# A change to a kernel

A Trainium2 kernel in raw Bass. Each change is traced through the code before it is run; then its result is given, and at the end why.

## The inputs

The reference program's inputs, by name, type and shape:

~~~text
x: float32 [3125, 128]
src: int32 [100000]
dst: int32 [100000]
edge_attr_16: float32 [100000, 16]
edge_attr_6: float32 [100000, 6]
L0_gnn_W: float32 [128, 128]
L0_gnn_a: float32 [4, 80]
L1_gnn_W_neigh: float32 [128, 128]
L1_gnn_b_neigh: float32 [128]
L1_gnn_W_self: float32 [128, 128]
L1_gnn_b_self: float32 [128]
L2_gnn_Wg: float32 [128, 128]
L2_gnn_Ws: float32 [128, 128]
L2_gnn_bg: float32 [128]
L2_gnn_W1: float32 [128, 512]
L2_gnn_b1: float32 [512]
L2_gnn_W2: float32 [512, 512]
L2_gnn_b2: float32 [512]
L2_gnn_W3: float32 [512, 128]
L2_gnn_b3: float32 [128]
L3_gnn_W: float32 [128, 128]
L3_gnn_b: float32 [128]
L3_gnn_We: float32 [6, 128]
L3_gnn_be: float32 [128]
~~~

## The kernel

This version passes the check below. Parts that the changes do not touch are left out, as marked.

~~~python
import concourse.bass as bass
from concourse import mybir
from contextlib import ExitStack
FP32 = mybir.dt.float32
BF16 = mybir.dt.bfloat16
FP16 = mybir.dt.float16
I32 = mybir.dt.int32
ALU = mybir.AluOpType
ACT = mybir.ActivationFunctionType
AX = mybir.AxisListType.X
ds = bass.ds
N = 3125
E = 100000
F = 128
# ... lines 15 to 18 left out
TS = 96
NT = -(-N // TS)
LAST = N - TS * (NT - 1)
NPAD = NT * TS
EP, EC = 125, 800
# ... lines 24 to 36 stand in the diff
E6C = 3 * EF3
OCOL = TS + E6C
HCOL = 64
FAR = 20000.0
# ... lines 41 to 47 left out
class Steps:
    def __init__(self, eng, sem):
        self.eng, self.sem, self.n, self.at = eng, sem, 0, 0
    def done(self, ins):
        ins.then_inc(self.sem, 1)
        self.n += 1
    def wait(self):
        self.eng.wait_ge(self.sem, self.at + self.n)
    def __call__(self, ins):
        self.done(ins)
        self.wait()
def gnn_stack(nc, x, src, dst, ea16, ea6, W0, a0, Wn, bn, Wsf, bs, Wg, Ws, bg, W1, b1, W2, b2, W3, b3, W4, b4, We, be, out):
    ctx = ExitStack()
    with ctx:
        def sb(name, shape, dt=FP32):
            return ctx.enter_context(nc.sbuf_tensor(name, shape, dt))
        def sem(name):
            return ctx.enter_context(nc.semaphore(name))
# ... lines 66 to 68 left out
        records = dram("records", [CH * NC, W])
        counts = dram("counts", [NT, TS, DW], FP16)
        arenaA = sb("arenaA", [128, NC * W])
        arenaB = sb("arenaB", [128, EC * W])
        arenaC = sb("arenaC", [128, 6 * EC + 500])
        ident = sb("ident", [128, 128])
        identb = sb("identb", [128, 128], BF16)
        ones = sb("ones", [128, 128])
# ... lines 77 to 85 stand in the diff
        xT, esum = arenaD[:, 0:NPAD], arenaD[:, NPAD:2 * NPAD]
        w0s = sb("w0s", [F, F])
        w0T = sb("w0T", [F, F])
        ablk = sb("ablk", [F, 2 * HEADS])
        edgeblk = sb("edgeblk", [128, 8 * HEADS])
        wcat = sb("wcat", [F, F + 2 * HEADS])
        wnT = sb("wnT", [F, F])
        wsT = sb("wsT", [F, F])
        wgs = sb("wgs", [F, 2, F])
        w4s = sb("w4s", [F, F])
        wext = sb("wext", [128, F])
        brow1 = sb("brow1", [2, F])
        brow3 = sb("brow3", [1, F])
# ... lines 99 to 107 stand in the diff
        smalls = sb("smalls", [128, 2, 48])
        ea16s = arenaA[0:EP, 0:EC * EF0]
        rec = arenaB[0:EP, :].rearrange("p (c w) -> p c w", w=W)
# ... lines 111 to 118 stand in the diff
        HE = EC // 2 * EF3
        ysflat = ys[:, :, :].rearrange("p t f -> p (t f)")
        e6h = [ysflat[0:EP, 0:HE], esum[0:EP, 0:HE]]
        TP = 3
        TT = NT // TP
        tpiece = ysflat[0:TS, HE:HE + TT * TW].rearrange("p (t w) -> p t w", w=TW)
        SP_ = 24
# ... lines 126 to 138 stand in the diff
        zerow = arenaC[:, 6 * EC - BANK:6 * EC]
        lut = arenaD[0:TS, 2 * NPAD - NC * 6:2 * NPAD].bitcast(BF16).rearrange("p (c h) -> p c h", h=12)
        o = 0
        stat = arenaC[:, o:o + UN * GR * 64].bitcast(BF16).rearrange("p (s f) -> p s f", f=128); o += UN * GR * 64
        statf = arenaC[:, o:o + UN * GR * TS].rearrange("p (s f) -> p s f", f=TS); o += UN * GR * TS
# ... lines 144 to 158 left out
        BW = BT * TS
# ... lines 160 to 163 left out
        acc = [ctx.enter_context(nc.psum_tensor(f"acc{b}", [128, BANK], FP32)) for b in range(8)]
        psT = acc[7][0:TS, 0:256].bitcast(BF16).rearrange("p (j e) -> p j e", j=GR)
        psS = acc[7][:, 256:256 + GR * HEADS * 3]
        ld_ends, ld_x, ld_e16, ld_e6, ld_w, ld_w2, ld_w3 = (
            sem(n) for n in ("ld_ends", "ld_x", "ld_e16", "ld_e6", "ld_w", "ld_w2", "ld_w3"))
        pool_step, pool_passed, consts, sent_done, e6_split = (sem(n) for n in ("pool_step", "pool_passed", "consts", "sent_done", "e6_split"))
        prep_in, prep_out = sem("prep_in"), sem("prep_out")
# ... lines 171 to 185 stand in the diff
        xh_ready, halves_ready, xT_in, xT_ready = (sem(n) for n in ("xh_ready", "halves_ready", "xT_in", "xT_ready"))
        tile_used, neigh_out, deg_in, deg_out = (sem(n) for n in ("tile_used", "neigh_out", "deg_in", "deg_out"))
        blk_ready, blk_used, out_done = sem("blk_ready"), sem("blk_used"), sem("out_done")
        mlp_in, mlp_out = sem("mlp_in"), sem("mlp_out")
        TURNS = NG // UN
        block = ctx.enter_context(nc.Block())
        @block.sync
        def _(sp):
            for lo, hi in ((0, 112), (112, EP)):
                sp.dma_start(srci[lo:hi, :], src.rearrange("(p c) -> p c", p=EP)[lo:hi, :]).then_inc(ld_ends, 16)
                sp.dma_start(dsti[lo:hi, :], dst.rearrange("(p c) -> p c", p=EP)[lo:hi, :]).then_inc(ld_ends, 16)
            sp.wait_ge(consts, 1)
            sp.dma_start(xs[0:TS, 0:NT - 1, :], x[0:TS * (NT - 1), :].rearrange("(t p) f -> p t f", p=TS)).then_inc(ld_x, 16)
            sp.dma_start(xs[0:LAST, NT - 1, :], x[TS * (NT - 1):N, :]).then_inc(ld_x, 16)
            sp.dma_start(w0s[:, :], W0).then_inc(ld_w, 16)
# ... lines 201 to 204 left out
            for j in range(8):
                sp.dma_start(edgeblk[EF0 * j:EF0 * j + EF0, HEADS * j:HEADS * j + HEADS],
                             a0[:, 2 * HF:2 * HF + EF0].rearrange("h d -> d h"), allow_slow_non_contiguous=True).then_inc(ld_w, 16)
            for lo, hi in ((0, 112), (112, EP)):
                sp.dma_start(ea16s[lo:hi, :], ea16.rearrange("(p c) d -> p (c d)", p=EP)[lo:hi, :]).then_inc(ld_e16, 16)
                for k in range(2):
                    sp.dma_start(e6h[k][lo:hi, :],
                                 ea6.rearrange("(p c) d -> p (c d)", p=EP)[lo:hi, k * HE:(k + 1) * HE]).then_inc(ld_e6, 16)
            for k in range(SP_):
                sp.dma_start(records.rearrange("(p c) w -> p c w", c=NC)[:, k * (NC // SP_):(k + 1) * (NC // SP_), :],
                             sent).then_inc(sent_done, 16)
            for to, frm in ((wnT[:, :], Wn), (wsT[:, :], Wsf),
                            (wgs[:, 0, :], Wg), (wgs[:, 1, :], Ws), (w4s[:, :], W4),
                            (brow1[0:1, :], bn.rearrange("(a f) -> a f", a=1)),
                            (brow1[1:2, :], bs.rearrange("(a f) -> a f", a=1)),
                            (brow3[0:1, :], b3.rearrange("(a f) -> a f", a=1)),
                            (bcol[:, 0:1], bg.rearrange("(p a) -> p a", a=1)),
# ... lines 222 to 227 left out
                sp.dma_start(to, frm, allow_slow_non_contiguous=True).then_inc(ld_w2, 16)
            for k in range(TP):
                sp.wait_ge(piece_ready, k + 1)
                sp.dma_start(table[k * TT * TS:(k + 1) * TT * TS, :].rearrange("(t p) f -> p t f", p=TS),
                             tpiece).then_inc(piece_done, 16)
# ... lines 233 to 245 stand in the diff
                sp.dma_start(to, frm).then_inc(ld_w3, 16)
            for lay in range(3):
                if lay:
                    sp.wait_ge(tile_used, NT * lay)
                sp.dma_start(ring0, counts[0, :, :]).then_inc(count_in[AR], 16)
                for s in range(AR):
                    sp.dma_start(ring[:, s, :], counts[1 + s, :, :]).then_inc(count_in[s], 16)
                with sp.Fori(1, (NT - 1) // AR) as i:
                    for s in range(AR):
                        sp.wait_ge(tile_used, i * AR + (NT * lay + 2 + s - AR))
                        sp.dma_start(ring[:, s, :],
                                     counts[ds(i * AR + (1 + s), 1), :, :].rearrange("t p d -> p (t d)")).then_inc(count_in[s], 16)
            sp.wait_ge(x_ready, 4)
            sp.dma_start(out[0:TS * (NT - 1), :].rearrange("(t p) f -> p t f", p=TS), xs[0:TS, 0:NT - 1, :]).then_inc(out_done, 16)
            sp.dma_start(out[TS * (NT - 1):N, :], xs[0:LAST, NT - 1, :]).then_inc(out_done, 16)
            sp.wait_ge(out_done, 32)
        @block.gpsimd
        def _(pool):
# ... lines 264 to 270 left out
            nc.gpsimd.memset(zerob[:, :], 0.0).then_inc(consts, 1)
            step.done(nc.gpsimd.memset(ones[:, :], 1.0))
            step.done(nc.gpsimd.memset(ident[:, :], 0.0))
            step.done(nc.gpsimd.memset(degsel[:, :], 0.0))
            step(nc.gpsimd.memset(tril[:, :], 1.0))
            step.done(nc.gpsimd.affine_select(out=tril[:, :], in_=tril[:, :], compare_op=ALU.is_gt, fill=0.0,
# ... lines 277 to 288 stand in the diff
            pool.sem_inc(consts, 1)
            pool.wait_ge(ld_e6, 64)
            for k in range(2):
                e = e6h[k].rearrange("p (c d) -> p c d", d=EF3)
                to = recb[:, k * (EC // 2):(k + 1) * (EC // 2), :]
                for part in range(3):
                    at = 2 * R_E6 + EF3 * part
                    step(nc.gpsimd.tensor_copy(to[:, :, at:at + EF3], e))
# ... lines 297 to 311 stand in the diff
                    pool.sem_inc(pool_passed, 1)
                    for s in range(HALF):
# ... lines 314 to 325 stand in the diff
                c0 = i * SLOTS + k * GR
                step(nc.gpsimd.tensor_copy(
                    rowid[:, k * GR:(k + 1) * GR],
                    recs[:, ds(c0, GR), R_DST:R_DST + 1].rearrange("p c w -> p (c w)").bitcast(I32)))
                pool.sem_inc(pool_passed, 1)
# ... lines 331 to 336 left out
            with pool.Fori(1, TURNS) as i:
                step.at = i * UN - UN
                for k in range(UN):
                    pool.wait_ge(msg_ready, i * UN + (k + 1 - UN))
                    gather(i, k)
        @block.tensor
        def _(pe):
            pe.wait_ge(consts, 2)
            pe.wait_ge(ld_w, 16 * (1 + 2 * HEADS + 8))
            nc.tensor.transpose(acc[0][:, 0:F], w0s[:, :], ident[:, :]).then_inc(prep_in, 1)
# ... lines 347 to 349 left out
            nc.tensor.transpose(acc[2][:, 0:F], wnT[:, :], ident[:, :]).then_inc(prep_in, 1)
            nc.tensor.transpose(acc[3][:, 0:F], wsT[:, :], ident[:, :]).then_inc(prep_in, 1)
            pe.wait_ge(prep_out, 4)
            pe.wait_ge(ld_x, 32)
            def turn_x(q, first):
                if q == 8:
                    pe.wait_ge(xT_ready, first + 1)
# ... lines 357 to 362 left out
            for t in range(NT):
                if t >= 4:
                    pe.wait_ge(prep_out, 4 + t - 3)
# ... lines 366 to 373 stand in the diff
                    last = nc.tensor.transpose(acc[5][:, k * EP:(k + 1) * EP], ein[:, k * 128:(k + 1) * 128], ident[0:EP, 0:EP])
                last.then_inc(eT_in, 1)
                pe.wait_ge(eT_out, i + 1)
                for k in range(4):
                    last = nc.tensor.matmul(acc[6][0:EP, k * 32:(k + 1) * 32], eT[:, k * EP:(k + 1) * EP], edgeblk[:, :],
# ... lines 379 to 382 left out
            pe.wait_ge(lut_in, 1)
# ... lines 384 to 386 left out
            last.then_inc(lut_pe, 1)
            pe.wait_ge(lut_act, 1)
            for k in range(24):
                if k >= 4:
                    pe.wait_ge(lut_act, k - 2)
                nc.tensor.matmul(acc[k % 4][0:TS, 0:NC // 2], s3T[:, k // 2, :], inTile[:, (k % 2) * (NC // 2):(k % 2 + 1) * (NC // 2)],
                                 start=True, stop=True).then_inc(lut_pe, 1)
            pe.wait_ge(lut_act, 25)
            pe.wait_ge(el_out, EC // 32)
            pe.wait_ge(prep_out, 4 + NT)
            pe.wait_ge(offs_read, 1)
            pe.wait_ge(zero_ready, 1)
            for b in range(7):
                last = nc.tensor.matmul(acc[b][:, :], zerob[:, :], zerow[:, :].bitcast(BF16)[:, 0:BANK], start=True, stop=False, skip_group_check=True)
            def turn_stat(i, k):
                pe.wait_ge(stat_ready, i * UN + k + 1)
                if not (isinstance(i, int) and i * UN + k == 0):
                    pe.wait_ge(looked, i * UN + k)
                for j in range(GR):
                    last = nc.tensor.transpose(psT[:, j, :], stat[:, (k % UN) * GR + j, 0:TS], identb[:, :])
                last.then_inc(turned, 1)
            def look_up(i, k):
                pe.wait_ge(dT_ready, i * UN + k + 1)
                for j in range(GR):
                    c = (i * UN + k) * GR + j
# ... lines 412 to 439 stand in the diff
            turn(0)
            with pe.Fori(1, TURNS - 1) as i:
                turn(i)
            turn(TURNS - 1, last=True)
            for lay in range(3):
# ... lines 445 to 458 left out
                def count_tile(k, tile, start):
                    for h, half in enumerate((xh, xl)):
                        for b, (at, n) in enumerate(DB):
                            last = nc.tensor.matmul(acc[b][:, 0:n], half[:, ds(k, 1), :].rearrange("p t f -> p (t f)"),
                                                    tile[:, at:at + n], start=start and h == 0, stop=False,
                                                    skip_group_check=True)
# ... lines 465 to 472 left out
                for q in range(NB):
                    tiles = range(q * BT, min(NT, q * BT + BT))
                    n = len(tiles) * TS
                    cols = slice(q * BW, q * BW + n)
                    if lay == 1:
                        at = 9 * q
# ... lines 479 to 515 left out
        def _(act):
# ... lines 517 to 530 left out
            for t in range(NT):
# ... lines 532 to 537 left out
                nc.scalar.copy(ssrc[:, t, :], acc[t % 4][0:TS, TW:TW + HEADS]).then_inc(prep_out, 1)
            act.wait_ge(ld_e16, 32)
            def edge_logits(i):
                nc.scalar.copy(ein[:, :], ea16s[:, ds(i * 512, 512)]).then_inc(ein_ready, 1)
                act.wait_ge(eT_in, i + 1)
                nc.scalar.copy(eT[:, :], acc[5][:, 0:4 * EP]).then_inc(eT_out, 1)
                act.wait_ge(el_in, i + 1)
                nc.scalar.copy(rec[:, ds(i * 32, 32), R_EA:R_EA + HEADS],
                               acc[6][0:EP, 0:128].rearrange("p (c h) -> p c h", h=HEADS)).then_inc(el_out, 1)
# ... lines 547 to 551 left out
            def copy_stat(i, k):
                act.wait_ge(turned, i * UN + k + 1)
                s = (k % UN) * GR
                nc.scalar.copy(dT[:, s:s + GR, :], psT[:, :, :]).then_inc(dT_ready, 1)
# ... lines 556 to 584 stand in the diff
                        copy_stat(i, k + 2)
# ... lines 586 to 606 stand in the diff
            turn(0)
            with act.Fori(1, TURNS - 1) as i:
                turn(i)
            turn(TURNS - 1, last=True)
            act.wait_ge(main_done, NC)
# ... lines 612 to 616 left out
            for lay in range(4):
# ... lines 618 to 625 left out
                if lay != 1:
                    act.wait_ge(tile_used, NT * (lay + 1))
                    for b, (at, n) in enumerate(DB):
                        nc.scalar.mul(neT[:, at:at + n], acc[b][:, 0:n], 1.0 / XS).then_inc(neigh_out, 1)
                else:
                    for q in range(NB):
                        n = min(NPAD - q * BW, BW)
                        at = 9 * q
                        act.wait_ge(mlp_in, at + 1)
                        nc.scalar.activation(h0[:, 0:n], acc[7][:, 0:n], ACT.Relu, bias=bcol[:, 0:1]).then_inc(mlp_out, 1)
                        for m in range(KH):
                            act.wait_ge(mlp_in, at + 2 + m)
                            nc.scalar.activation(h1[:, m, 0:n], acc[m][:, 0:n], ACT.Tanh, bias=bcol[:, 1 + m:2 + m]).then_inc(mlp_out, 1)
                        for m in range(KH):
                            act.wait_ge(mlp_in, at + 6 + m)
                            nc.scalar.activation(h2[:, m, 0:n], acc[4 + m][:, 0:n], ACT.Tanh, bias=bcol[:, 1 + KH + m:2 + KH + m]).then_inc(mlp_out, 1)
        @block.vector
        def _(dve):
            step = Steps(dve, dve_step)
# ... lines 645 to 687 stand in the diff
                if part < 2:
                    step(V.tensor_tensor(ssrc[:, :, :], ssrc[:, :, :], s3[:, :, :, part], ALU.subtract))
            step(V.memset(mf[0:1, 0, :], 0.0))
# ... lines 691 to 713 stand in the diff
            dve.wait_ge(maps_ready, 1)
            dve.wait_ge(consts, 3)
            dve.wait_ge(recs_in, 16)
            V.memset(zerow[:, :], 0.0).then_inc(zero_ready, 1)
            def stat_group(i, k):
# ... lines 719 to 728 stand in the diff
                z = smalls[:, k % 2, 0:16]
                z3 = z.rearrange("p (j h) -> p j h", h=HEADS)
                dve.wait_ge(src_logits, i * UN + k + 1)
                V.tensor_reduce(z, psS[:, :].rearrange("p (a b) -> p a b", b=3), AX, ALU.add).then_inc(looked, 1)
# ... lines 733 to 741 left out
                V.tensor_tensor(z3, z3, m.rearrange("p (j a) -> p j a", a=1).to_broadcast([128, GR, HEADS]), ALU.subtract).then_inc(shifted, 1)
            def messages(i, k):
# ... lines 744 to 751 left out
                if not (isinstance(i, int) and i * UN + k < 2):
                    dve.wait_ge(main_done, (i * UN + k) * GR - GR)
# ... lines 754 to 757 left out
            def one_hot(i, k, j):
# ... lines 759 to 761 left out
                V.tensor_scalar(hot[j], iotad[:, :], recs[:, ds(c, 1), R_DC:R_DC + 1].rearrange("p c w -> p (c w)"),
                                None, ALU.is_equal).then_inc(hot_ready, 1)
# ... lines 764 to 781 left out
            before = step.n
            with dve.Fori(1, TURNS - 1) as i:
                step.at = i * PER_TURN - PER_TURN
                turn(i)
                assert step.n == before + PER_TURN
# ... lines 787 to 793 stand in the diff
            V.tensor_scalar(scr, yr, 0.0, None, ALU.min).then_inc(elu_in, 1)
            dve.wait_ge(elu_in, 1)
            step(V.scalar_tensor_tensor(yr, yr, 0.0, xr, ALU.max, ALU.add))
            dve.wait_ge(elu_exp, 1)
            step(V.scalar_tensor_tensor(yr, scr, -1.0, yr, ALU.add, ALU.add))
            def wide(v):
                return v.rearrange("p (t a) -> p t a", a=1).to_broadcast([TS, NT, F])
            def norm():
# ... lines 802 to 806 left out
                V.tensor_scalar(st[0:TS, 0, :], st[0:TS, 0, :], 1.0 / F, EPS, ALU.mult, ALU.add).then_inc(root_in, 1)
            for lay in range(4):
# ... lines 809 to 811 left out
                V.tensor_tensor(xr, xr, wide(st[0:TS, 2, :]), ALU.mult).then_inc(x_ready, 1)
# ... lines 813 to 816 left out
                V.scalar_tensor_tensor(xl, xr, XS, xh, ALU.mult, ALU.subtract).then_inc(halves_ready, 1)
# ... lines 818 to 858 left out
~~~

## The check

Each version is built for the chip and then run in the instruction-level simulator with its race detector on. The run must end, and the outputs must be finite and agree with the reference within bounds. A version can fail by a data race, a semaphore race, a deadlock, NaN or inf, wrong values, a read of memory that it has not written, or a refusal by the build. The simulator fills memory that was never written with NaN and refuses most reads of bytes that still belong to an earlier tile. The race detector takes semaphore waits and drains, with what follows from them, as order. Queue order serves between TensorE's matmuls and transposes, except in the row-tile case below; on another engine it does not order a compute instruction's write after an earlier compute instruction's read, whatever the distance. It also counts as data races, when nothing orders them, two engines on one PSUM bank and 32-partition quadrant, reads included; two matmuls from different row tiles of one tiling mode into one bank and quadrant; and two Pool instructions in which different Q7 cores both read or both write the same 16 partitions, the cores being counted from each operand's start partition. A wait on an engine's compute instruction covers its earlier compute instructions. Most reads of SBUF or PSUM bytes last written under another tensor's name are refused, padding included.

## Change 1, to the kernel above

~~~diff
--- before.py
+++ after.py
@@ -24,13 +24,17 @@
 CH = 128
 GR = 4
 UN = 4
-NC = -(-(E // CH + NT) // (GR * UN)) * GR * UN
+NBIN = 2 * NT
+NC = -(-(E // CH + NBIN) // (GR * UN)) * GR * UN
 NG = NC // GR
 SLOTS = GR * UN
 BANK = 512
 DW = 3136
 DB = [(b * BANK, min(BANK, DW - b * BANK)) for b in range(-(-DW // BANK))]
-CEN = 1562
+HB = 3
+LOW = HB * BANK
+HW_ = DW - LOW
+BLOCKS = [64, 96, 160, 240, 240]
 W = 16
 R_DST, R_DC, R_SL, R_EA, R_E6 = 0, 1, 2, 3, 7
 TW = F + HEADS
@@ -77,9 +81,9 @@
         zerob = sb("zerob", [128, 128], BF16)
         tril = sb("tril", [128, 128])
         degsel = sb("degsel", [128, F])
-        iotad = sb("iotad", [128, DW], FP16)
+        iotad = sb("iotad", [128, HW_], FP16)
         iotas = sb("iotas", [128, TS], BF16)
-        binid = sb("binid", [128, NT])
+        binid = sb("binid", [128, NBIN])
         xs = sb("xs", [128, NT, F])
         ys = sb("ys", [128, NT, F])
         arenaD = sb("arenaD", [128, 2 * NPAD])
@@ -99,9 +103,10 @@
         bcol = sb("bcol", [F, 1 + 2 * KH])
         ssrc = sb("ssrc", [TS, NT, HEADS])
         s3 = sb("s3", [TS, NT, HEADS, 3], BF16)
-        bins = sb("bins", [128, 8, NT])
-        binsi = sb("binsi", [128, NT], I32)
-        tmap = sb("tmap", [1, 3, NC + 1], I32)
+        bins = sb("bins", [128, 6, NBIN])
+        carry = sb("carry", [EP, NBIN])
+        binsi = sb("binsi", [128, NBIN], I32)
+        tmap = sb("tmap", [1, 2, NC + 1], I32)
         st = sb("st", [128, 3, NT])
         places = sb("places", [EP, 2, SLOTS], I32)
         rowid = sb("rowid", [128, SLOTS], I32)
@@ -111,8 +116,14 @@
         recb = arenaB[0:EP, :].bitcast(BF16).rearrange("p (c w) -> p c w", w=2 * W)
         parts = [arenaC[0:EP, k * EC:(k + 1) * EC] for k in range(6)]
         srci, dsti = parts[0].bitcast(I32), parts[1].bitcast(I32)
-        mask, cum, srcf, tidf, pos, zero = parts
-        posi, parti = parts[5].bitcast(I32), parts[1].bitcast(I32)
+        srcf, half, tidf, work, pos = parts[0], parts[1], parts[2], parts[3], parts[4]
+        posi = parts[5].bitcast(I32)
+        MB = max(BLOCKS)
+        binb = parts[0][:, 0:EC // 2].bitcast(BF16)
+        masks = [parts[0][:, EC // 2 + k * MB // 2:EC // 2 + (k + 1) * MB // 2] for k in range(2)]
+        cums = [parts[1][:, k * MB:(k + 1) * MB] for k in range(2)]
+        zero = parts[2][:, 0:MB]
+        whole = [parts[2][:, (k + 1) * MB:(k + 2) * MB].bitcast(I32) for k in range(2)]
         eT = arenaC[:, 6 * EC:6 * EC + 4 * EP]
         ein = xT[0:EP, 0:512]
         batch = xT[0:EP, 512:512 + 2 * SLOTS * W].rearrange("p (h s w) -> p h s w", h=2, s=SLOTS)
@@ -126,13 +137,15 @@
         sent = esum[:, HE:HE + NC // SP_ * W].rearrange("p (c w) -> p c w", w=W)
         mf = arenaC[0:NT, 0:3 * (NC + 1)].rearrange("p (k c) -> p k c", k=3)
         s3T = arenaC[0:NT, 3 * (NC + 1):3 * (NC + 1) + 6 * TS].bitcast(BF16).rearrange("p (k s) -> p k s", k=12)
+        assert 3 * (NC + 1) + 6 * TS <= 5 * EC
         inTile = arenaC[0:NT, 6 * EC:6 * EC + NC // 2].bitcast(BF16)
         endc = bins[0:NT, 0, 0:2]
+        beside = bins[0:NT, 1, 0:NT]
         recs = arenaA[:, :].rearrange("p (c w) -> p c w", w=W)
         recsb = arenaA[:, :].bitcast(BF16).rearrange("p (c w) -> p c w", w=2 * W)
-        hot = [arenaB[:, s * DW // 2:(s + 1) * DW // 2].bitcast(FP16) for s in range(GR)]
-        o = GR * DW // 2
-        stage = arenaB[0:TS, o:o + DW].bitcast(FP16); o += DW
+        hot = [arenaB[:, s * HW_ // 2:(s + 1) * HW_ // 2].bitcast(FP16) for s in range(GR)]
+        o = GR * HW_ // 2
+        stage = arenaB[0:TS, o:o + DW // 2].bitcast(FP16); o += DW // 2
         msg = arenaB[:, o:o + 2 * GR * F].rearrange("p (s f) -> p s f", f=F); o += 2 * GR * F
         gt = arenaB[:, o:o + SLOTS * TW].rearrange("p (s w) -> p s w", w=TW); o += SLOTS * TW
         assert o <= EC * W
@@ -171,15 +184,17 @@
         piece_ready, piece_done = sem("piece_ready"), sem("piece_done")
         ein_ready, eT_in, eT_out, el_in, el_out = (sem(n) for n in ("ein_ready", "eT_in", "eT_out", "el_in", "el_out"))
         dve_step, act_step, act_passed = sem("dve_step"), sem("act_step"), sem("act_passed")
-        totals_ready, prefix_in, rank_done = (sem(n) for n in ("totals_ready", "prefix_in", "rank_done"))
+        totals_ready, prefix_in = (sem(n) for n in ("totals_ready", "prefix_in"))
         maps_ready, recs_in = sem("maps_ready"), sem("recs_in")
         scattered = [sem(f"scattered{h}") for h in range(2)]
         gathered = [sem(f"gathered{s}") for s in range(SLOTS)]
         stat_ready, statf_ready, turned, dT_ready = (sem(n) for n in ("stat_ready", "statf_ready", "turned", "dT_ready"))
         src_logits, looked, shifted, exped, msg_ready = (sem(n) for n in ("src_logits", "looked", "shifted", "exped", "msg_ready"))
-        hot_ready, main_done, evac_done, stage_free, stored = (
-            sem(n) for n in ("hot_ready", "main_done", "evac_done", "stage_free", "stored"))
-        lut_in, lut_pe, lut_act, banks_free = (sem(n) for n in ("lut_in", "lut_pe", "lut_act", "banks_free"))
+        hot_ready, main_done, copied, six_out, six_zero, released = (
+            sem(n) for n in ("hot_ready", "main_done", "copied", "six_out", "six_zero", "released"))
+        half_out, half_stored, half_free = ([sem(f"{n}{h}") for h in ("low", "high")] for n in ("out_", "stored_", "free_"))
+        ranked = sem("ranked")
+        lut_in, lut_pe, lut_act = (sem(n) for n in ("lut_in", "lut_pe", "lut_act"))
         offs_read, zero_ready, chunk_ids, esum_ready = (sem(n) for n in ("offs_read", "zero_ready", "chunk_ids", "esum_ready"))
         count_in = [sem(f"count_in{s}") for s in range(AR + 1)]
         elu_in, elu_exp, root_in, root_out, x_ready = (sem(n) for n in ("elu_in", "elu_exp", "root_in", "root_out", "x_ready"))
@@ -233,13 +248,14 @@
             for h in range(2):
                 sp.wait_ge(scattered[h], 8 * EC)
             sp.dma_start(arenaA[:, :], records.rearrange("(p c) w -> p (c w)", c=NC)).then_inc(recs_in, 16)
-            sp.sem_inc(stage_free, 2)
+            for h in range(2):
+                sp.sem_inc(half_free[h], 1)
             with sp.Fori(0, NT) as t:
-                sp.wait_ge(evac_done, t + 1)
-                sp.dma_start(counts[ds(t, 1), :, :].rearrange("t p d -> p (t d)"),
-                             stage[:, ds((t % 2) * DW, DW)]).then_inc(stored, 16)
-                sp.wait_ge(stored, t * 16 + 16)
-                sp.sem_inc(stage_free, 1)
+                for h, (lo, hi) in enumerate(((0, LOW), (LOW, DW))):
+                    sp.wait_ge(half_out[h], t + 1)
+                    sp.dma_start(counts[ds(t, 1), :, lo:hi].rearrange("t p d -> p (t d)"), stage[:, lo:hi]).then_inc(half_stored[h], 16)
+                    sp.wait_ge(half_stored[h], t * 16 + 16)
+                    sp.sem_inc(half_free[h], 1)
             sp.wait_ge(main_done, NC)
             sp.wait_ge(msg_ready, NG)
             for to, frm in ((w1s, W1), (w2s, W2.rearrange("(k p) n -> p k n", p=F)), (w3s, W3.rearrange("(k p) n -> p k n", p=F))):
@@ -277,12 +293,12 @@
                                               base=0, pattern=[[1, 128]], channel_multiplier=-1))
             step.done(nc.gpsimd.affine_select(out=degsel[:, :], in_=degsel[:, :], compare_op=ALU.not_equal, fill=1.0,
                                               base=-OCOL, pattern=[[0, F]], channel_multiplier=1))
-            step.done(nc.gpsimd.iota(binid[:, :], pattern=[[1, NT]], base=0, channel_multiplier=0,
+            step.done(nc.gpsimd.iota(binid[:, :], pattern=[[1, NBIN]], base=0, channel_multiplier=0,
                                      allow_small_or_imprecise_dtypes=True))
             step(nc.gpsimd.affine_select(out=ident[:, :], in_=ident[:, :], compare_op=ALU.not_equal, fill=1.0,
                                          base=0, pattern=[[-1, 128]], channel_multiplier=1))
             nc.gpsimd.tensor_copy(identb[:, :], ident[:, :]).then_inc(consts, 1)
-            step.done(nc.gpsimd.iota(iotad[:, :], pattern=[[1, DW]], base=-CEN, channel_multiplier=0,
+            step.done(nc.gpsimd.iota(iotad[:, :], pattern=[[1, HW_]], base=0, channel_multiplier=0,
                                      allow_small_or_imprecise_dtypes=True))
             step(nc.gpsimd.iota(iotas[:, :], pattern=[[1, TS]], base=0, channel_multiplier=0,
                                      allow_small_or_imprecise_dtypes=True))
@@ -297,15 +313,11 @@
                     if part < 2:
                         step(nc.gpsimd.tensor_tensor(e, e, to[:, :, at:at + EF3], ALU.subtract))
             pool.wait_ge(sent_done, 16 * SP_)
-            pool.wait_ge(rank_done, 1)
-            nc.gpsimd.iota(mf[:, 1, :], pattern=[[1, NC + 1]], base=0, channel_multiplier=0,
-                           allow_small_or_imprecise_dtypes=True).then_inc(chunk_ids, 1)
-            pool.wait_ge(el_out, EC // 32)
             HALF = SLOTS
             def scatter(i):
                 for h in range(2):
                     c0 = i * (2 * HALF) + h * HALF
-                    if not isinstance(i, int):
+                    if not (isinstance(i, int) and i == 0):
                         pool.wait_ge(scattered[h], i * (16 * HALF))
                     step.done(nc.gpsimd.tensor_copy(places[:, h, :], posi[:, ds(c0, HALF)]))
                     step(nc.gpsimd.tensor_copy(batch[:, h, :, :], rec[:, ds(c0, HALF), :]))
@@ -314,12 +326,25 @@
                         nc.gpsimd.indirect_dma_start(
                             out=records, out_offset=bass.IndirectOffsetOnAxis(ap=places[:, h, s:s + 1], axis=0),
                             in_=batch[:, h, s, :], in_offset=None).then_inc(scattered[h], 16)
-            scatter(0)
-            with pool.Fori(1, EC // (2 * HALF)) as i:
-                step.at = i * 4 - 4
-                scatter(i)
-            step.n += 2 * (EC // HALF) - 8
+            start = 0
+            before = step.n
+            for blk, cols in enumerate(BLOCKS):
+                pool.wait_ge(ranked, blk + 1)
+                pool.wait_ge(el_out, (start + cols) // 32)
+                if start + cols == EC:
+                    nc.gpsimd.iota(mf[:, 1, :], pattern=[[1, NC + 1]], base=0, channel_multiplier=0,
+                                   allow_small_or_imprecise_dtypes=True).then_inc(chunk_ids, 1)
+                first, end = start // (2 * HALF), (start + cols) // (2 * HALF)
+                if blk == 0:
+                    scatter(0)
+                    first = 1
+                step.n = before + 4
+                with pool.Fori(first, end) as i:
+                    step.at = i * 4 - 4
+                    scatter(i)
+                start += cols
             step.at = 0
+            step.n = before + 2 * (EC // HALF)
             pool.wait_ge(recs_in, 16)
             pool.wait_ge(piece_done, 16 * TP)
             def gather(i, k):
@@ -366,8 +391,8 @@
                 nc.tensor.matmul(acc[t % 4][0:TS, 0:F + 2 * HEADS], xT[:, t * TS:(t + 1) * TS], wcat[:, :],
                                  start=True, stop=True).then_inc(prep_in, 1)
             pe.wait_ge(totals_ready, 1)
-            nc.tensor.matmul(acc[4][0:EP, 0:NT], tril[0:EP, 0:EP], bins[0:EP, 0, :], start=True, stop=True)
-            nc.tensor.matmul(acc[4][:, 64:64 + NT], ones[0:EP, :], bins[0:EP, 0, :], start=True, stop=True).then_inc(prefix_in, 1)
+            nc.tensor.matmul(acc[4][0:EP, 0:NBIN], tril[0:EP, 0:EP], bins[0:EP, 0, :], start=True, stop=True)
+            nc.tensor.matmul(acc[4][:, 128:128 + NBIN], ones[0:EP, :], bins[0:EP, 0, :], start=True, stop=True).then_inc(prefix_in, 1)
             def edge_logits(i):
                 pe.wait_ge(ein_ready, i + 1)
                 for k in range(4):
@@ -412,28 +437,42 @@
                     last = nc.tensor.matmul(psS[:, j * 12:(j + 1) * 12], dT[:, (k % UN) * GR + j, :],
                                             lut[:, ds(c, 1), :].rearrange("p c h -> p (c h)"), start=True, stop=True)
                 last.then_inc(src_logits, 1)
-            def main(i, k, chunks):
-                pe.wait_ge(msg_ready, i * UN + k + 1)
-                pe.wait_ge(statf_ready, i * UN + k + 1)
-                for j in chunks:
-                    c = (i * UN + k) * GR + j
-                    s = (k % UN) * GR + j
-                    pe.wait_ge(banks_free, c + 1)
-                    pe.wait_ge(hot_ready, c + 1)
-                    for b, (at, n) in enumerate(DB):
-                        nc.tensor.matmul(acc[b][:, 0:n], stat[:, s, :], hot[j][:, at:at + n], start=False, stop=False,
-                                         skip_group_check=True)
-                    nc.tensor.matmul(acc[6][0:TS, HCOL:HCOL + F], statf[:, s, :], msg[:, (k % 2) * GR + j, :],
-                                     start=False, stop=False, skip_group_check=True).then_inc(main_done, 1)
+            def products(i, k, j, high):
+                s = (k % UN) * GR + j
+                pe.wait_ge(hot_ready, (i * UN + k) * GR + (j + 1))
+                for b, (at, n) in enumerate(DB[HB:] if high else DB[:HB]):
+                    nc.tensor.matmul(acc[b + HB * high][:, 0:n], stat[:, s, :], hot[j][:, b * BANK:b * BANK + n],
+                                     start=False, stop=False, skip_group_check=True)
+                nc.tensor.matmul(acc[6][0:TS, HCOL:HCOL + F], statf[:, s, :], msg[:, (k % 2) * GR + j, :],
+                                 start=False, stop=False, skip_group_check=True).then_inc(main_done, 1)
+            def group(i, k, ahead, chunk):
+                for j in range(GR):
+                    chunk(j)
+                    if ahead and j == 0:
+                        turn_stat(i, k + 2)
+                    if ahead and j == 1:
+                        look_up(i, k + 2)
             def turn(i, last=False):
                 for k in range(UN):
-                    main(i, k, (0,))
-                    if not (last and k + 2 >= UN):
-                        turn_stat(i, k + 2)
-                    main(i, k, (1,))
-                    if not (last and k + 2 >= UN):
-                        look_up(i, k + 2)
-                    main(i, k, (2, 3))
+                    ahead = not (last and k + 2 >= UN)
+                    pe.wait_ge(msg_ready, i * UN + k + 1)
+                    pe.wait_ge(statf_ready, i * UN + k + 1)
+                    code = pe.value_load(tmap[0:1, 1, ds(i * UN + k, 1)], min_val=0, max_val=NBIN + 1)
+                    with pe.If(code == 0):
+                        def chunk(j):
+                            own = pe.value_load(tmap[0:1, 0, ds((i * UN + k) * GR + j, 1)], min_val=1, max_val=NBIN + 1)
+                            pe.wait_ge(released, own)
+                            with pe.If(own % 2 == 1):
+                                products(i, k, j, 0)
+                            with pe.Else():
+                                products(i, k, j, 1)
+                        group(i, k, ahead, chunk)
+                    with pe.Else():
+                        pe.wait_ge(released, code)
+                        with pe.If(code % 2 == 1):
+                            group(i, k, ahead, lambda j: products(i, k, j, 0))
+                        with pe.Else():
+                            group(i, k, ahead, lambda j: products(i, k, j, 1))
             for k in range(2):
                 turn_stat(0, k)
                 look_up(0, k)
@@ -556,29 +595,43 @@
                 if not (isinstance(i, int) and i * UN + k < UN):
                     act.wait_ge(main_done, (i * UN + k) * GR - (UN - 1) * GR)
                 nc.scalar.copy(statf[:, s:s + GR, :], stat[:, s:s + GR, 0:TS]).then_inc(statf_ready, 1)
+            def evacuate(code, high):
+                banks = list(enumerate(DB))[HB:2 * HB] if high else list(enumerate(DB))[:HB]
+                for b, (at, n) in banks:
+                    last = nc.scalar.copy(stage[:, at:at + n], acc[b][0:TS, 0:n])
+                last.then_inc(copied, 1)
+                act.wait_ge(copied, code)
+                for b, (at, n) in banks:
+                    last = nc.scalar.copy(acc[b][0:TS, 0:n], zerow[0:TS, 0:n])
+                last.then_inc(half_out[high], 1)
             def check_chunk(i, k, j):
                 c = (i * UN + k) * GR + j
-                ends = act.value_load(tmap[0:1, 1, ds(c, 1)], min_val=0, max_val=1)
-                with act.If(ends != 0):
-                    tile = act.value_load(tmap[0:1, 0, ds(c, 1)], min_val=0, max_val=NT - 1)
+                now = act.value_load(tmap[0:1, 0, ds(c, 1)], min_val=1, max_val=NBIN + 1)
+                then = act.value_load(tmap[0:1, 0, ds(c + 1, 1)], min_val=1, max_val=NBIN + 1)
+                with act.If(now != then):
+                    code = act.value_load(tmap[0:1, 0, ds(c, 1)], min_val=1, max_val=NBIN)
+                    order = (code + 1) // 2
                     act.wait_ge(main_done, c + 1)
-                    act.wait_ge(stage_free, tile + 1)
-                    for b, (at, n) in enumerate(DB):
-                        nc.scalar.copy(stage[:, ds((tile % 2) * DW + at, n)], acc[b][0:TS, 0:n])
-                    nc.scalar.copy(ys[0:TS, ds(tile, 1), :].rearrange("p t f -> p (t f)"), acc[6][0:TS, HCOL:HCOL + F]).then_inc(act_step, 1)
-                    act.wait_ge(act_step, tile + 1)
-                    for b in range(7):
-                        n = BANK if b < 6 else HCOL + F
-                        last = nc.scalar.copy(acc[b][0:TS, 0:n], zerow[0:TS, 0:n])
-                    last.then_inc(evac_done, 1)
-                    act.wait_ge(evac_done, tile + 1)
-                    act.sem_inc(act_passed, 1)
-                act.sem_inc(banks_free, 1)
+                    with act.If(now % 2 == 1):
+                        act.wait_ge(half_free[0], order)
+                        evacuate(code, 0)
+                    with act.Else():
+                        act.wait_ge(half_free[1], order)
+                        nc.scalar.copy(stage[:, 2 * LOW:DW], acc[6][0:TS, 0:DW - 2 * LOW])
+                        nc.scalar.copy(ys[0:TS, ds(order - 1, 1), :].rearrange("p t f -> p (t f)"), acc[6][0:TS, HCOL:HCOL + F]).then_inc(six_out, 1)
+                        act.wait_ge(six_out, order)
+                        nc.scalar.copy(acc[6][0:TS, 0:HCOL + F], zerow[0:TS, 0:HCOL + F]).then_inc(six_zero, 1)
+                        act.wait_ge(six_zero, order)
+                        act.wait_ge(half_out[0], order)
+                        act.sem_inc(released, 1)
+                        evacuate(code, 1)
+                        act.wait_ge(half_out[1], order)
+                        act.sem_inc(released, 1)
             def turn(i, last=False):
                 for k in range(UN):
                     if not (last and k + 1 >= UN):
                         exp_group(i, k + 1)
-                    ending = act.value_load(tmap[0:1, 2, ds(i * UN + k, 1)], min_val=0, max_val=GR)
+                    ending = act.value_load(tmap[0:1, 1, ds(i * UN + k + NG, 1)], min_val=0, max_val=GR)
                     with act.If(ending != 0):
                         check_chunk(i, k, 0)
                     if not (last and k + 2 >= UN):
@@ -586,21 +639,6 @@
                     with act.If(ending != 0):
                         for j in range(1, GR):
                             check_chunk(i, k, j)
-                    with act.If(ending == 0):
-                        act.sem_inc(banks_free, GR)
-            act.wait_ge(lut_pe, 1)
-            for k in range(2):
-                last = nc.scalar.copy(s3T[:, k * 6:k * 6 + 6, :], acc[k][0:NT, :].bitcast(BF16)[:, 0:6 * TS].rearrange("p (k s) -> p k s", k=6))
-            last.then_inc(lut_act, 1)
-            for k in range(24):
-                act.wait_ge(lut_pe, k + 2)
-                last = nc.scalar.copy(lut[:, (k % 2) * (NC // 2):(k % 2 + 1) * (NC // 2), k // 2], acc[k % 4][0:TS, 0:NC // 2])
-                last.then_inc(lut_act, 1)
-            act.wait_ge(lut_act, 25)
-            act.sem_inc(lut_in, 1)
-            act.wait_ge(maps_ready, 1)
-            act.wait_ge(zero_ready, 1)
-            act.sem_inc(banks_free, 1)
             copy_stat(0, 0)
             exp_group(0, 0)
             copy_stat(0, 1)
@@ -645,43 +683,66 @@
             V = nc.vector
             dve.wait_ge(ld_ends, 64)
             step.done(V.tensor_copy(rec[:, :, R_DST].bitcast(I32), dsti))
-            step.done(V.tensor_scalar(rec[:, :, R_DC], dsti, float(-CEN), None, ALU.add))
-            step.done(V.tensor_copy(srcf, srci))
-            step(V.tensor_scalar(pos.bitcast(I32), srci, 5, None, ALU.logical_shift_right))
-            step(V.tensor_scalar(tidf, pos.bitcast(I32), 1.0 / 3, -1.0 / 3, ALU.mult, ALU.add))
+            step.done(V.tensor_copy(work, srci))
+            step.done(V.tensor_scalar(pos, dsti, float(LOW), -float(LOW), ALU.is_ge, ALU.mult))
+            step(V.tensor_scalar(posi, srci, 5, None, ALU.logical_shift_right))
+            step.done(V.tensor_tensor(rec[:, :, R_DC], pos, dsti, ALU.add))
+            step(V.tensor_scalar(tidf, posi, 1.0 / 3, -1.0 / 3, ALU.mult, ALU.add))
             step(V.tensor_scalar(tidf, tidf, RNE, None, ALU.add))
             step(V.tensor_scalar(tidf, tidf, -RNE, None, ALU.add))
-            step(V.scalar_tensor_tensor(rec[:, :, R_SL], tidf, float(-TS), srcf, ALU.mult, ALU.add))
+            step(V.scalar_tensor_tensor(rec[:, :, R_SL], tidf, float(-TS), work, ALU.mult, ALU.add))
+            step.done(V.tensor_scalar(half, pos, -1023.0 / LOW, 1.0, ALU.mult, ALU.add))
+            step(V.tensor_scalar(work, pos, -0.5 / LOW, None, ALU.mult))
+            step.done(V.tensor_tensor(work, work, tidf, ALU.add))
+            dve.wait_ge(consts, 2)
+            step.wait()
+            for t in range(NT):
+                step(V.scalar_tensor_tensor(pos, tidf, binid[0:EP, t:t + 1], half, ALU.is_equal, ALU.mult,
+                                            accum_out=bins[0:EP, 1, t:t + 1]))
+            step(V.tensor_copy(binsi[0:EP, 0:NT], bins[0:EP, 1, 0:NT]))
+            step.done(V.tensor_scalar(binsi[0:EP, NT:NBIN], binsi[0:EP, 0:NT], 10, None, ALU.logical_shift_right))
+            step.done(V.tensor_scalar(binb, work, 2.0, None, ALU.mult))
+            step(V.tensor_scalar(binsi[0:EP, 0:NT], binsi[0:EP, 0:NT], 1023, None, ALU.bitwise_and))
             step.done(V.memset(zero, 0.0))
-            step(V.memset(pos, 0.0))
-            dve.wait_ge(consts, 2)
-            for b in range(NT):
-                step(V.tensor_scalar(mask, tidf, binid[0:EP, b:b + 1], 0.0, ALU.is_equal, ALU.add, accum_out=bins[0:EP, 0, b:b + 1]))
-            V.tensor_copy(bins[0:EP, 1, :], bins[0:EP, 0, :]).then_inc(totals_ready, 1)
+            V.tensor_copy(bins[0:EP, 0, :].rearrange("p (t h) -> p h t", h=2),
+                          binsi[0:EP, :].rearrange("p (h t) -> p h t", h=2)).then_inc(totals_ready, 1)
+            dve.wait_ge(totals_ready, 1)
+            step.wait()
             dve.wait_ge(prefix_in, 1)
-            step(V.tensor_scalar(bins[:, 2, :], acc[4][:, 64:64 + NT], float(CH - 1), None, ALU.add))
+            step(V.tensor_scalar(bins[:, 2, :], acc[4][:, 128:128 + NBIN], float(CH - 1), None, ALU.add))
             step(V.tensor_copy(binsi[:, :], bins[:, 2, :]))
             step(V.tensor_scalar(binsi[:, :], binsi[:, :], 7, None, ALU.logical_shift_right))
+            step.done(V.memset(bins[:, 5, :], 0.0))
             step(V.tensor_copy(bins[:, 3, :], binsi[:, :]))
             step(V.tensor_scalar(bins[:, 3, :], bins[:, 3, :], 1.0, None, ALU.max))
-            step(V.memset(bins[:, 5, :], 0.0))
             step(V.tensor_tensor_scan(bins[:, 4, :], bins[:, 3, :], bins[:, 5, :], 0.0, ALU.add, ALU.add))
-            step(V.tensor_tensor(bins[:, 6, :], bins[:, 4, :], bins[:, 3, :], ALU.subtract))
-            step(V.tensor_scalar(bins[:, 6, :], bins[:, 6, :], float(CH), -1.0, ALU.mult, ALU.add))
-            V.tensor_tensor(bins[0:EP, 7, :], bins[0:EP, 6, :], acc[4][0:EP, 0:NT], ALU.add).then_inc(offs_read, 1)
+            step(V.tensor_tensor(bins[:, 2, :], bins[:, 4, :], bins[:, 3, :], ALU.subtract))
+            step(V.tensor_scalar(bins[:, 2, :], bins[:, 2, :], float(CH), -1.0, ALU.mult, ALU.add))
+            V.tensor_tensor(carry[:, :], bins[0:EP, 2, :], acc[4][0:EP, 0:NBIN], ALU.add).then_inc(offs_read, 1)
             dve.wait_ge(offs_read, 1)
-            for b in range(NT):
-                step(V.tensor_scalar(mask, tidf, binid[0:EP, b:b + 1], None, ALU.is_equal))
-                step(V.tensor_tensor_scan(cum, mask, zero, bins[0:EP, 7, b:b + 1], ALU.add, ALU.add))
-                step(V.tensor_tensor(cum, cum, mask, ALU.mult))
-                step(V.tensor_tensor(pos, pos, cum, ALU.add))
-            step(V.tensor_copy(posi, pos))
-            step.done(V.tensor_scalar(parti, posi, CH - 1, None, ALU.bitwise_and))
-            step(V.tensor_scalar(mask.bitcast(I32), posi, 7, None, ALU.logical_shift_right))
-            step(V.tensor_copy(srcf, mask.bitcast(I32)))
-            step(V.tensor_copy(tidf, parti))
-            step(V.scalar_tensor_tensor(pos, tidf, float(NC), srcf, ALU.mult, ALU.add))
-            V.tensor_copy(posi, pos).then_inc(rank_done, 1)
+            start = 0
+            for cols in BLOCKS:
+                at = slice(start, start + cols)
+                for b in range(0, NBIN, 2):
+                    for u in range(2):
+                        step.done(V.tensor_scalar(masks[u].bitcast(BF16)[:, 0:cols], binb[:, at], binid[0:EP, b + u:b + u + 1], None, ALU.is_equal))
+                    step.wait()
+                    for u in range(2):
+                        step.done(V.tensor_tensor_scan(cums[u][:, 0:cols], masks[u].bitcast(BF16)[:, 0:cols], zero[:, 0:cols],
+                                                       carry[:, b + u:b + u + 1], ALU.add, ALU.add))
+                    step.wait()
+                    for u in range(2):
+                        step.done(V.tensor_copy(carry[:, b + u:b + u + 1], cums[u][:, cols - 1:cols]))
+                        step(V.copy_predicated(pos[:, at], masks[u].bitcast(mybir.dt.int16)[:, 0:cols], cums[u][:, 0:cols]))
+                step(V.tensor_copy(posi[:, at], pos[:, at]))
+                step.done(V.tensor_scalar(whole[0][:, 0:cols], posi[:, at], CH - 1, None, ALU.bitwise_and))
+                step(V.tensor_scalar(whole[1][:, 0:cols], posi[:, at], 7, None, ALU.logical_shift_right))
+                step.done(V.tensor_copy(cums[0][:, 0:cols], whole[0][:, 0:cols]))
+                step(V.tensor_copy(cums[1][:, 0:cols], whole[1][:, 0:cols]))
+                step(V.scalar_tensor_tensor(pos[:, at], cums[0][:, 0:cols], float(NC), cums[1][:, 0:cols], ALU.mult, ALU.add))
+                V.tensor_copy(posi[:, at], pos[:, at]).then_inc(ranked, 1)
+                start += cols
+            dve.wait_ge(ranked, len(BLOCKS))
             dve.wait_ge(prep_out, 4 + NT)
             for part in range(3):
                 step(V.tensor_copy(s3[:, :, :, part], ssrc[:, :, :]))
@@ -691,23 +752,24 @@
             dve.wait_ge(chunk_ids, 1)
             for k in range(2):
                 if k:
-                    step(V.tensor_copy(bins[:, 5, :], bins[:, 4, :]))
-                    step(V.memset(bins[:, 5, NT - 1:NT], FAR))
+                    step(V.tensor_copy(beside, bins[0:NT, 4, 1:NBIN:2]))
+                    step(V.memset(beside[:, NT - 1:NT], FAR))
                 else:
-                    step(V.tensor_tensor(bins[:, 5, :], bins[:, 4, :], bins[:, 3, :], ALU.subtract))
-                step(V.tensor_tensor(bins[0:NT, 6, :], bins[0:NT, 5, :], ident[0:NT, 0:NT], ALU.mult))
-                step(V.tensor_reduce(endc[:, k:k + 1], bins[0:NT, 6, :], AX, ALU.add))
+                    step(V.tensor_tensor(beside, bins[0:NT, 4, 0:NBIN:2], bins[0:NT, 3, 0:NBIN:2], ALU.subtract))
+                step(V.tensor_tensor(bins[0:NT, 2, 0:NT], beside, ident[0:NT, 0:NT], ALU.mult))
+                step(V.tensor_reduce(endc[:, k:k + 1], bins[0:NT, 2, 0:NT], AX, ALU.add))
             step(V.tensor_scalar(mf[:, 2, 0:NC], mf[:, 1, 0:NC], endc[:, 0:1], None, ALU.is_ge))
             dve.wait_ge(el_out, EC // 32)
             V.scalar_tensor_tensor(inTile, mf[:, 1, 0:NC], endc[:, 1:2], mf[:, 2, 0:NC], ALU.is_lt, ALU.mult).then_inc(lut_in, 1)
-            for b in range(NT):
+            for b in range(NBIN):
                 step(V.scalar_tensor_tensor(mf[0:1, 0, :], mf[0:1, 1, :], bins[0:1, 4, b:b + 1], mf[0:1, 0, :], ALU.is_ge, ALU.add))
-            m = mf[0:1, 0, :]
-            step.done(V.tensor_scalar(tmap[:, 0, 0:NC], m[:, 0:NC], float(NT - 1), None, ALU.min))
-            step.done(V.tensor_tensor(tmap[:, 1, 0:NC], m[:, 1:NC + 1], m[:, 0:NC], ALU.subtract))
-            m4 = m[:, 0:NC].rearrange("p (g j) -> p g j", j=GR)
-            e4 = m[:, 1:NC + 1].rearrange("p (g j) -> p g j", j=GR)
-            step(V.tensor_tensor(tmap[:, 2, 0:NG].rearrange("p (g j) -> p g j", j=1), e4[:, :, GR - 1:GR], m4[:, :, 0:1], ALU.subtract))
+            step.done(V.tensor_scalar(tmap[:, 0, :], mf[0:1, 0, :], 1.0, None, ALU.add))
+            m4 = mf[0:1, 0, 0:NC].rearrange("p (g j) -> p g j", j=GR)
+            e4 = mf[0:1, 0, 1:NC + 1].rearrange("p (g j) -> p g j", j=GR)
+            one = mf[0:1, 2, 0:NG].rearrange("p (g j) -> p g j", j=1)
+            step.done(V.tensor_tensor(tmap[:, 1, NG:2 * NG].rearrange("p (g j) -> p g j", j=1), e4[:, :, GR - 1:GR], m4[:, :, 0:1], ALU.subtract))
+            step(V.tensor_tensor(one, m4[:, :, GR - 1:GR], m4[:, :, 0:1], ALU.is_equal))
+            step(V.scalar_tensor_tensor(tmap[:, 1, 0:NG].rearrange("p (g j) -> p g j", j=1), m4[:, :, 0:1], 1.0, one, ALU.add, ALU.mult))
             dve.wait_ge(lut_in, 2)
             step(V.memset(stat[:, :, :], 0.0))
             V.memset(stat[:, :, OCOL:OCOL + 2], 1.0).then_inc(maps_ready, 1)
@@ -719,10 +781,9 @@
                 s = (k % UN) * GR
                 if not (isinstance(i, int) and i * UN + k < UN):
                     dve.wait_ge(main_done, (i * UN + k) * GR - (UN - 1) * GR)
-                for j in range(GR):
-                    c = (i * UN + k) * GR + j
-                    V.tensor_scalar(stat[:, s + j, 0:TS], iotas[:, :], recs[:, ds(c, 1), R_SL:R_SL + 1].rearrange("p c w -> p (c w)"),
-                                    None, ALU.is_equal)
+                V.tensor_tensor(stat[:, s:s + GR, 0:TS],
+                                iotas[:, :].rearrange("p (a f) -> p a f", a=1).to_broadcast([128, GR, TS]),
+                                recs[:, ds((i * UN + k) * GR, GR), R_SL:R_SL + 1].to_broadcast([128, GR, TS]), ALU.is_equal)
                 V.tensor_copy(stat[:, s:s + GR, TS:OCOL],
                               recsb[:, ds((i * UN + k) * GR, GR), 2 * R_E6:2 * R_E6 + E6C]).then_inc(stat_ready, 1)
             def logits(i, k):
@@ -787,7 +848,8 @@
             step.at = 0
             step.n = before + PER_TURN * (TURNS - 2)
             turn(TURNS - 1, last=True)
-            dve.wait_ge(evac_done, NT)
+            for h in range(2):
+                dve.wait_ge(half_out[h], NT)
             dve.wait_ge(esum_ready, 1)
             step.done(V.memset(neT[:, DW:NPAD], 0.0))
             V.memset(esum[:, DW:NPAD], 0.0).then_inc(esum_ready, 1)
~~~

### Trace

1. Hunks in order.
- Constants: `NBIN`, a new `NC`, `HB`, `LOW`, `HW_`, `BLOCKS`; `CEN` goes.
- SBUF: `iotad`, `binid`, `bins`, `binsi`, `tmap` resized, `carry` added.
- `arenaC` views: `work`, `half`, `binb`, `masks`, `cums`, `zero`, `whole`.
- `beside`; `hot` and `stage` sized by halves.
- Semaphores: `rank_done`, `evac_done`, `stage_free`, `stored`, `banks_free` go; `copied`, `six_out`, `six_zero`, `released`, `ranked` and `half_*` come.
- SP: `counts` stored in halves.
- Pool: iotas resized; scatter follows `ranked` by block.
- PE: prefix matmuls into `acc[4]` at columns 0 and 128; `products`, `group` and branches on `tmap`.
- ACT: `evacuate` and `check_chunk` rewritten; a block before the first `copy_stat(0, 0)` deleted.
- DVE: preparation, ranking, `tmap`, `stat_group`, and the final waits on `half_out`.

2. Constants. NT = 33, NBIN = 66. `-(-(E // CH + NBIN) // (GR * UN)) * GR * UN` is 781 + 66 = 847, rounded up to NC = 848. NG = 212 and TURNS = 53. LOW = 1536 and HW_ = 1600, which is three banks plus 64 columns. `BLOCKS` sums to 800. In `arenaB`, 3200 + 1568 + 1024 + 2112 = 7904 floats against 12800, so the new layout fits.

3. Does the sentinel fill still cover `records`? `SP_ = 24` is unchanged and NC // 24 = 35. The loop writes columns 0 to 839 of 848; the old NC of 816 gave exactly 34 per piece. Scatter fills about 781.25 + 33 = 814 chunks on typical data. Chunks 840 to 847 would then have no writer. The SP load of `records` into `arenaA` reads all 848. This is a fault, met after the whole scatter.

4. DVE start, overlap of views. `srci` is parts[0] and `dsti` is parts[1]. `half` overwrites `dsti` after `step.done(V.tensor_tensor(rec[:, :, R_DC], pos, dsti, ALU.add))`. Is that ordered? The four `step(...)` calls that follow wait for the cumulative count, so the reader has finished. `pos` is rewritten in the histogram loop only after `step.wait()`. `work` is rewritten after the waited `R_SL` instruction. All of these close.

5. Histogram values. For a high destination, `pos` = -1536, so `half` = 1 + 1023 = 1024. The accumulated sum is low + 1024 * high with at most 800 edges per partition, exact in fp32. Shifting by 10 gives the high count and masking by 1023 the low. The bin number 2 * tile + half is at most 65, exact in BF16. The arithmetic is right.

6. Order within the extraction. The sequence is:
 `step(V.tensor_copy(binsi[0:EP, 0:NT], bins[0:EP, 1, 0:NT]))`
 `step.done(V.tensor_scalar(binsi[0:EP, NT:NBIN], binsi[0:EP, 0:NT], 10, ...))`
 `step.done(V.tensor_scalar(binb, work, 2.0, None, ALU.mult))`
 `step(V.tensor_scalar(binsi[0:EP, 0:NT], binsi[0:EP, 0:NT], 1023, ...))`
 The copy is waited for. The shift then reads columns 0 to 32 of `binsi`, and `done` only increments `dve_step`. The `binb` instruction also only increments. The mask instruction then writes the same columns 0 to 32 on the same 125 partitions. Does any wait stand between? `Steps.__call__` issues its wait after its own instruction, so the first wait after the shift follows the write. The check states that queue order on VectorE does not order a write after an earlier read, at any distance. The intervening `binb` instruction supplies neither a semaphore wait nor a drain. This is an unordered pair on every schedule, early in the run. The stored numbers may well be right, but the detector counts the pair.

7. Ranking loop, b = 0: two masks and a wait, two scans and a wait, then the copy of the last column to `carry` beside the predicated copy into `pos`. `carry` was last read by the scans, which are waited. At b = 2 the masks are rewritten after `step(V.copy_predicated(...))`. `zero` occupies parts[2] columns 0 to 239, over `tidf`, whose last reader finished before the memset. At a block's end, `ranked` follows the last copy to `posi`; the next block's first masks come behind it, but its operands `masks` and `binb` were waited earlier. `cums` inputs are read by a waited instruction. The loop closes.

8. Scatter limits. Block ends are 64, 160, 320, 560 and 800, all divisible by 32. The Fori ranges are 1..2, 2..5, 5..10, 10..17 and 17..25. `step.at = i * 4 - 4` with `step.n` starting at before + 4 matches four counts per trip. Block 0 waits for `el_out` 2, then the scatter proceeds. No hang here.

9. The deleted ACT block. It held `last.then_inc(lut_act, 1)` once and then 24 times, `act.sem_inc(lut_in, 1)`, and the waits on `maps_ready` and `zero_ready`. Was it moved? The hunk offsets are +39 at 556, +53 at 586 and +38 at 645, equal to the shown additions and removals, so nothing is inserted elsewhere in ACT. PE still has `pe.wait_ge(lut_act, 1)` and `pe.wait_ge(lut_act, 25)`, and DVE `dve.wait_ge(lut_in, 2)`. The old total of 25 is exactly 1 + 24, all from the removed lines. PE would stop at `lut_act`, ACT at `turned`, DVE at `lut_in`.

10. `released` too. The first bin has code 1, and PE waits for `released` 1. ACT increments it only after `main_done`, which needs those products. No initial increment replaces the old one on `banks_free`. This is a second certain hang, behind the first.

11. Remaining places. The prefix matmul regions in `acc[4]` are columns 0..65 and 128..193, disjoint and within one bank. High products use `acc[3]` to `acc[6]` and hot columns 0..1599. ACT's `tmap` loads lose the direct `maps_ready` wait, but ACT stops at `turned` before reaching them.

12. Ranking. The `binsi` write after read comes first, before totals and ranking. The short sentinel fill follows at the `records` load. The missing `lut_act` increments leave the run hanging, but a hang shows only once every engine has stopped. The forecast is a data race on `binsi` reported first, with the deadlock as the strongest rival should races be reported only after a run that ends.

Verdict before the run: it fails with a data race (chance of passing: 2 in 100).

### Result

The version produced NaN or inf.

~~~text
NonfiniteError: records has 16384 nan elements, 0.9433962264150944%
~~~

## Trying a fix

Step 3 found it: the message's 16384 elements are 128 × 8 × 16, or 8/848 of `records`. `SP_` must divide `NC` and fit `esum`. The patch also cures steps 6 and 9; step 10 needs two initial `released` increments, since codes 1 and 2 start on free banks.

~~~diff
--- before.py
+++ after.py
@@ -134,5 +134,5 @@
         TT = NT // TP
         tpiece = ysflat[0:TS, HE:HE + TT * TW].rearrange("p (t w) -> p t w", w=TW)
-        SP_ = 24
+        SP_ = NC // SLOTS
         sent = esum[:, HE:HE + NC // SP_ * W].rearrange("p (c w) -> p c w", w=W)
         mf = arenaC[0:NT, 0:3 * (NC + 1)].rearrange("p (k c) -> p k c", k=3)
@@ -640,4 +640,17 @@
                         for j in range(1, GR):
                             check_chunk(i, k, j)
+            act.wait_ge(lut_pe, 1)
+            for k in range(2):
+                last = nc.scalar.copy(s3T[:, k * 6:k * 6 + 6, :], acc[k][0:NT, :].bitcast(BF16)[:, 0:6 * TS].rearrange("p (k s) -> p k s", k=6))
+            last.then_inc(lut_act, 1)
+            for k in range(24):
+                act.wait_ge(lut_pe, k + 2)
+                last = nc.scalar.copy(lut[:, (k % 2) * (NC // 2):(k % 2 + 1) * (NC // 2), k // 2], acc[k % 4][0:TS, 0:NC // 2])
+                last.then_inc(lut_act, 1)
+            act.wait_ge(lut_act, 25)
+            act.sem_inc(lut_in, 1)
+            act.wait_ge(maps_ready, 1)
+            act.wait_ge(zero_ready, 1)
+            act.sem_inc(released, 2)
             copy_stat(0, 0)
             exp_group(0, 0)
@@ -701,5 +714,5 @@
                                             accum_out=bins[0:EP, 1, t:t + 1]))
             step(V.tensor_copy(binsi[0:EP, 0:NT], bins[0:EP, 1, 0:NT]))
-            step.done(V.tensor_scalar(binsi[0:EP, NT:NBIN], binsi[0:EP, 0:NT], 10, None, ALU.logical_shift_right))
+            step(V.tensor_scalar(binsi[0:EP, NT:NBIN], binsi[0:EP, 0:NT], 10, None, ALU.logical_shift_right))
             step.done(V.tensor_scalar(binb, work, 2.0, None, ALU.mult))
             step(V.tensor_scalar(binsi[0:EP, 0:NT], binsi[0:EP, 0:NT], 1023, None, ALU.bitwise_and))
~~~

`SP_` becomes 53, so 53 pieces of 16 chunks cover all 848, and each `sent` view takes 256 columns. The restored ACT block supplies 25 `lut_act` increments and the second `lut_in`. `released` then runs from 2 to 68, while the trailing chunks ask for 67. The shift of `binsi` is waited for. The main risks are left-out users of `act_step` or `sent`, and a further fault in the new branches, which no run has reached. Chance of passing: 77 in 100.

The patched version passed the check.

The pass confirms that all of `records` is filled and that the run ends without a reported race; the patched version was not run on a chip. The patch cures the fault and gives up no part of the change. "`SP_` must divide `NC`" holds only for equal pieces: a shorter last piece would serve too. No run tested alone the ACT block.

## Why change 1 failed

The rule that decides is the check's own: memory never written is NaN. It comes into play because SP loads the whole of `records` into `arenaA`, and scatter fills only slots that hold edges. Before the change the 816 columns split evenly into `SP_` pieces, which protected these lines. On a chip, leftover HBM bytes would be loaded as records, and `R_DST` feeds `rowid` for the gather, so rows outside the table can be asked for (from the code, not run).

The trace in hindsight. Step 3 had the real fault, with the right columns. Step 12 went wrong by ranking the `binsi` pair of step 6 above it. By the stated rule no printed line orders that pair, but the run that stopped at the NaN did not report it, and the patched version puts a wait between the two. Step 6's closing claim, "the detector counts the pair", therefore did not hold in the run that stopped at the NaN, which had executed both instructions, and nothing is settled about a chip.

Step 3 placed the load after the whole scatter. The load's waits, `scattered[h]` at `8 * EC`, are reachable before any hang: Pool's scatter needs `ld_e6`, `ranked`, `el_out`, `sent_done` and its own semaphores, none of which depends on PE's `lut_act` stop.

Step 8 called all block ends divisible by 32, but 560 is not. Its ranges are still right: `(start + cols) // (2 * HALF)` floors 17.5 to 17, and the last block starts at 17, so columns 544 to 559 are scattered there.

Steps 9 and 10 named missing `lut_act`, `lut_in` and `released` increments. From the code these would hang a run that got past the NaN (not run). Restoring the old single increment on `released` would not do. The low branch of `check_chunk` never increments it, so code 2 would wait for a second count that only the end of its own bin brings.

To carry over. When a change alters a size that a fill splits by a fixed piece count, divide it out, find the unwritten remainder, and check which whole-tensor load meets it before any later hang.
